# DLRM tower: context rows carried through the pair-row moves, transposes spread over the lookups, last two tiles' h2 and y in spare PSUM, trimmed gram rows

A Trainium2 kernel in raw Bass, reviewed for correctness before it was run.

## The reference

~~~python
import numpy as np
import jax
import jax.numpy as jnp
def _softmax(x, axis=-1):
    return jax.nn.softmax(x, axis=axis)
def _gelu(x):
    return jax.nn.gelu(x, approximate=True)
def _silu(x):
    return jax.nn.silu(x)
def _sigmoid(x):
    return jax.nn.sigmoid(x)
def _layernorm(x, axis=-1, eps=1e-05):
    m = jnp.mean(x, axis=axis, keepdims=True)
    v = jnp.var(x, axis=axis, keepdims=True)
    return (x - m) / jnp.sqrt(v + eps)
def _scatter_add(tgt, idx, src, axis=0):
    return tgt.at[idx].add(src)
def _segment_sum(src, seg, n):
    return jax.ops.segment_sum(src, seg, n)
kernel_name = 'mk_dlrm_tower_d1_rec_r8_cc8c44'
def setup_inputs(seed: int=0):
    np.random.seed(seed)
    _w = jnp.asarray
    def _rec_inputs():
        import jax
        import jax.numpy as jnp
        _tk = jax.random.key(seed)
        dense_ctx = jax.random.normal(jax.random.fold_in(_tk, 190), (512, 16), jnp.float32)
        ids = jnp.stack([jax.random.randint(jax.random.fold_in(_tk, 200 + f), (512,), 0, v, jnp.int32) for f, v in enumerate([125000, 12500, 12500, 1250, 1000, 1250, 1000, 1000, 1000, 1250, 1250, 1000, 1000, 1250, 1250, 1000, 1250, 12500, 1250, 1250, 1000, 1000, 1250, 12500, 12500, 12500, 12500])], axis=1)
        tbl_0 = 0.05 * jax.random.normal(jax.random.fold_in(_tk, 500 + 0), (125000, 128), jnp.float32)
        tbl_1 = 0.05 * jax.random.normal(jax.random.fold_in(_tk, 500 + 1), (12500, 128), jnp.float32)
        tbl_2 = 0.05 * jax.random.normal(jax.random.fold_in(_tk, 500 + 2), (12500, 128), jnp.float32)
        tbl_3 = 0.05 * jax.random.normal(jax.random.fold_in(_tk, 500 + 3), (1250, 128), jnp.float32)
        tbl_4 = 0.05 * jax.random.normal(jax.random.fold_in(_tk, 500 + 4), (1000, 128), jnp.float32)
        tbl_5 = 0.05 * jax.random.normal(jax.random.fold_in(_tk, 500 + 5), (1250, 128), jnp.float32)
        tbl_6 = 0.05 * jax.random.normal(jax.random.fold_in(_tk, 500 + 6), (1000, 128), jnp.float32)
        tbl_7 = 0.05 * jax.random.normal(jax.random.fold_in(_tk, 500 + 7), (1000, 128), jnp.float32)
        tbl_8 = 0.05 * jax.random.normal(jax.random.fold_in(_tk, 500 + 8), (1000, 128), jnp.float32)
        tbl_9 = 0.05 * jax.random.normal(jax.random.fold_in(_tk, 500 + 9), (1250, 128), jnp.float32)
        tbl_10 = 0.05 * jax.random.normal(jax.random.fold_in(_tk, 500 + 10), (1250, 128), jnp.float32)
        tbl_11 = 0.05 * jax.random.normal(jax.random.fold_in(_tk, 500 + 11), (1000, 128), jnp.float32)
        tbl_12 = 0.05 * jax.random.normal(jax.random.fold_in(_tk, 500 + 12), (1000, 128), jnp.float32)
        tbl_13 = 0.05 * jax.random.normal(jax.random.fold_in(_tk, 500 + 13), (1250, 128), jnp.float32)
        tbl_14 = 0.05 * jax.random.normal(jax.random.fold_in(_tk, 500 + 14), (1250, 128), jnp.float32)
        tbl_15 = 0.05 * jax.random.normal(jax.random.fold_in(_tk, 500 + 15), (1000, 128), jnp.float32)
        tbl_16 = 0.05 * jax.random.normal(jax.random.fold_in(_tk, 500 + 16), (1250, 128), jnp.float32)
        tbl_17 = 0.05 * jax.random.normal(jax.random.fold_in(_tk, 500 + 17), (12500, 128), jnp.float32)
        tbl_18 = 0.05 * jax.random.normal(jax.random.fold_in(_tk, 500 + 18), (1250, 128), jnp.float32)
        tbl_19 = 0.05 * jax.random.normal(jax.random.fold_in(_tk, 500 + 19), (1250, 128), jnp.float32)
        tbl_20 = 0.05 * jax.random.normal(jax.random.fold_in(_tk, 500 + 20), (1000, 128), jnp.float32)
        tbl_21 = 0.05 * jax.random.normal(jax.random.fold_in(_tk, 500 + 21), (1000, 128), jnp.float32)
        tbl_22 = 0.05 * jax.random.normal(jax.random.fold_in(_tk, 500 + 22), (1250, 128), jnp.float32)
        tbl_23 = 0.05 * jax.random.normal(jax.random.fold_in(_tk, 500 + 23), (12500, 128), jnp.float32)
        tbl_24 = 0.05 * jax.random.normal(jax.random.fold_in(_tk, 500 + 24), (12500, 128), jnp.float32)
        tbl_25 = 0.05 * jax.random.normal(jax.random.fold_in(_tk, 500 + 25), (12500, 128), jnp.float32)
        tbl_26 = 0.05 * jax.random.normal(jax.random.fold_in(_tk, 500 + 26), (12500, 128), jnp.float32)
        _rk = jax.random.fold_in(_tk, 7)
        W_top1 = 0.0521996 * jax.random.normal(jax.random.fold_in(_tk, 801), (367, 512), jnp.float32)
        W_top2 = 0.0441942 * jax.random.normal(jax.random.fold_in(_tk, 802), (512, 256), jnp.float32)
        W_top3 = 0.0625 * jax.random.normal(jax.random.fold_in(_tk, 803), (256, 1), jnp.float32)
        b_top1 = jnp.zeros((512,), jnp.float32)
        b_top2 = jnp.zeros((256,), jnp.float32)
        return (dense_ctx, ids, tbl_0, tbl_1, tbl_2, tbl_3, tbl_4, tbl_5, tbl_6, tbl_7, tbl_8, tbl_9, tbl_10, tbl_11, tbl_12, tbl_13, tbl_14, tbl_15, tbl_16, tbl_17, tbl_18, tbl_19, tbl_20, tbl_21, tbl_22, tbl_23, tbl_24, tbl_25, tbl_26, W_top1, b_top1, W_top2, b_top2, W_top3)
    dense_ctx, ids, tbl_0, tbl_1, tbl_2, tbl_3, tbl_4, tbl_5, tbl_6, tbl_7, tbl_8, tbl_9, tbl_10, tbl_11, tbl_12, tbl_13, tbl_14, tbl_15, tbl_16, tbl_17, tbl_18, tbl_19, tbl_20, tbl_21, tbl_22, tbl_23, tbl_24, tbl_25, tbl_26, W_top1, b_top1, W_top2, b_top2, W_top3 = _rec_inputs()
    def _L0_rec_setup():
        import jax, jax.numpy as jnp
        import numpy as np
        def _tri_indices(num_feas):
            return np.array([i * num_feas + j for j in range(1, num_feas) for i in range(j)], dtype=np.int32)
        key = jax.random.key(seed)
        batch, num_feas, embed_dim = (2048, 27, 128)
        inputs = jax.random.normal(key, (batch, num_feas, embed_dim), dtype=jnp.float32)
        return {'inputs': inputs, 'num_feas': num_feas}
    _L0_rec_all = _L0_rec_setup()
    _L0_rec_in = {k: v for k, v in _L0_rec_all.items() if k in ()}
    del _L0_rec_all
    return {'dense_ctx': dense_ctx, 'ids': ids, 'tbl_0': tbl_0, 'tbl_1': tbl_1, 'tbl_2': tbl_2, 'tbl_3': tbl_3, 'tbl_4': tbl_4, 'tbl_5': tbl_5, 'tbl_6': tbl_6, 'tbl_7': tbl_7, 'tbl_8': tbl_8, 'tbl_9': tbl_9, 'tbl_10': tbl_10, 'tbl_11': tbl_11, 'tbl_12': tbl_12, 'tbl_13': tbl_13, 'tbl_14': tbl_14, 'tbl_15': tbl_15, 'tbl_16': tbl_16, 'tbl_17': tbl_17, 'tbl_18': tbl_18, 'tbl_19': tbl_19, 'tbl_20': tbl_20, 'tbl_21': tbl_21, 'tbl_22': tbl_22, 'tbl_23': tbl_23, 'tbl_24': tbl_24, 'tbl_25': tbl_25, 'tbl_26': tbl_26, 'W_top1': W_top1, 'b_top1': b_top1, 'W_top2': W_top2, 'b_top2': b_top2, 'W_top3': W_top3}
def reference(dense_ctx, ids, tbl_0, tbl_1, tbl_2, tbl_3, tbl_4, tbl_5, tbl_6, tbl_7, tbl_8, tbl_9, tbl_10, tbl_11, tbl_12, tbl_13, tbl_14, tbl_15, tbl_16, tbl_17, tbl_18, tbl_19, tbl_20, tbl_21, tbl_22, tbl_23, tbl_24, tbl_25, tbl_26, W_top1, b_top1, W_top2, b_top2, W_top3):
    import jax
    import jax.numpy as jnp
    def _L0_rec_ref(inputs, num_feas):
        import jax, jax.numpy as jnp
        import numpy as np
        def _tri_indices(num_feas):
            return np.array([i * num_feas + j for j in range(1, num_feas) for i in range(j)], dtype=np.int32)
        dot = jnp.einsum('bnd,bmd->bnm', inputs, inputs)
        idx = jnp.asarray(_tri_indices(num_feas))
        flat = dot.reshape(inputs.shape[0], num_feas * num_feas)
        return flat[:, idx]
    e = jnp.stack([tbl_0[ids[:, 0]], tbl_1[ids[:, 1]], tbl_2[ids[:, 2]], tbl_3[ids[:, 3]], tbl_4[ids[:, 4]], tbl_5[ids[:, 5]], tbl_6[ids[:, 6]], tbl_7[ids[:, 7]], tbl_8[ids[:, 8]], tbl_9[ids[:, 9]], tbl_10[ids[:, 10]], tbl_11[ids[:, 11]], tbl_12[ids[:, 12]], tbl_13[ids[:, 13]], tbl_14[ids[:, 14]], tbl_15[ids[:, 15]], tbl_16[ids[:, 16]], tbl_17[ids[:, 17]], tbl_18[ids[:, 18]], tbl_19[ids[:, 19]], tbl_20[ids[:, 20]], tbl_21[ids[:, 21]], tbl_22[ids[:, 22]], tbl_23[ids[:, 23]], tbl_24[ids[:, 24]], tbl_25[ids[:, 25]], tbl_26[ids[:, 26]]], axis=1)
    z = _L0_rec_ref(e, 27)
    z = z.reshape(z.shape[0], -1)
    h = jnp.concatenate([z, dense_ctx], axis=1)
    h = jnp.maximum(h @ W_top1 + b_top1, 0.0)
    h = jnp.maximum(h @ W_top2 + b_top2, 0.0)
    y = h @ W_top3
    return y
_drawn_inputs = setup_inputs
def setup_inputs(seed=0):
    import zlib
    import numpy as np
    out = dict(_drawn_inputs(seed))
    spreads = {'b_top1': (0.0, 0.1), 'b_top2': (0.0, 0.1)}
    factors = {}
    for name, (base, spread) in spreads.items():
        noise = np.random.default_rng([zlib.crc32(name.encode()), seed]).standard_normal(out[name].shape)
        drawn = base * np.exp(spread * noise) if base else spread * noise
        out[name] = jnp.asarray(drawn.astype(out[name].dtype))
    for name, factor in factors.items():
        out[name] = (out[name] * factor).astype(out[name].dtype)
    return out
~~~

## The kernel before

This version passed the check below.

~~~python
from contextlib import ExitStack
import concourse.bass as bass
from concourse import mybir
F32 = mybir.dt.float32
F32R = mybir.dt.float32r
I32 = mybir.dt.int32
ALU = mybir.AluOpType
ACT = mybir.ActivationFunctionType
P = 128
QUAD = 32
QUADS = P // QUAD
LOOKED_UP = [4, 6, 7, 8, 11, 12, 15, 20, 21]
ROWS_K = 125
def runs(features):
    out = []
    for n, f in enumerate(features):
        if out and out[-1][1] + out[-1][2] == f:
            out[-1][2] += 1
        else:
            out.append([n, f, 1])
    return out
def build_tower(nc, ids, ids_by_feature, dense_ctx_t, tables, W1, b1, W2, b2, W3, out):
    batch, FEATS = ids.shape
    D = tables[0].shape[1]
    TILES = batch // P
    CTX = dense_ctx_t.shape[0]
    H1, H2 = W2.shape
    H1C, H2C = H1 // P, H2 // P
    SLOTS = (FEATS - 1 + 1) // QUADS + 1
    MOVED_SLOTS = 3
    K_SLOTS = SLOTS - MOVED_SLOTS
    SHORT = QUADS * MOVED_SLOTS - 2
    GAP = QUAD - SHORT
    assert QUADS * 2 * MOVED_SLOTS - 2 <= GAP
    FIRST_SLOT = [1, 1, 0, 0]
    CTX_AT = QUADS * MOVED_SLOTS - 1
    assert CTX_AT + CTX <= QUAD
    gathered_features = [f for f in range(FEATS) if f not in LOOKED_UP]
    FGROUPS = [gathered_features[n:n + 4] for n in range(0, len(gathered_features), 4)]
    NFG = len(FGROUPS)
    NK = len(LOOKED_UP)
    CH = tables[LOOKED_UP[0]].shape[0] // ROWS_K
    SPRAY = 120
    RING = 3
    DVE_CH = CH - 1
    SG = QUADS
    UNITG = 8
    UNITS = P // (SG * UNITG)
    WIDTH = SG * (FEATS - 1)
    with ExitStack() as ctx:
        def sb(name, shape, dt=F32):
            return ctx.enter_context(nc.sbuf_tensor(name, shape, dt))
        def pb(name, shape):
            return ctx.enter_context(nc.psum_tensor(name, shape, F32))
        def sem(name):
            return ctx.enter_context(nc.semaphore(name))
        ids_sb = sb("ids_sb", [P, TILES, FEATS], I32)
        emb = sb("emb", [P, TILES, sum(map(len, FGROUPS)), D])
        embT = sb("embT", [P, TILES, P, QUAD])
        table = sb("table", [P, RING, CH, D])
        idrow = sb("idrow", [P, RING, batch], I32)
        idrel = sb("idrel", [P, 2, batch])
        hi = sb("hi", [P, 2, CH, D], F32R)
        lo = sb("lo", [P, 2, CH, D], F32R)
        onehot = sb("onehot", [P, 2, CH, batch], F32R)
        base_i = sb("base_i", [P, 1], I32)
        base_f = sb("base_f", [P, 1])
        pairs = sb("pairs", [P, 2, SLOTS, P])
        w1_sb = sb("w1_sb", [P, K_SLOTS, H1])
        w2_sb = sb("w2_sb", [P, H1C, H2])
        w3_sb = sb("w3_sb", [P, H2C])
        b1_sb = sb("b1_sb", [P, H1C])
        b2_sb = sb("b2_sb", [P, H2C])
        h1T = sb("h1T", [P, H1C, P])
        h2T = sb("h2T", [P, H2C, P])
        y_sb = sb("y_sb", [P, TILES])
        ident = sb("ident", [P, P])
        zero = sb("zero", [P, 1])
        chunk = sb("chunk", [P, 1])
        near = sb("near", [P, batch])
        tr_ps = pb("tr_ps", [P, 2, 4, P])
        gram_ps = pb("gram_ps", [P, 2, UNITG, P])
        acc = pb("acc", [P, 2, 4 * P])
        ids_loaded = sem("ids_loaded")
        table_loaded = [sem(f"table_loaded{r}") for r in range(RING)]
        gathered = [sem(f"gathered{g}") for g in range(NFG)]
        w1_zeroed = sem("w1_zeroed")
        zero_ready = sem("zero_ready")
        pads_zeroed = sem("pads_zeroed")
        ident_zero = sem("ident_zero")
        ident_ready = sem("ident_ready")
        base_i_ready = sem("base_i_ready")
        base_f_ready = sem("base_f_ready")
        idrel_ready = sem("idrel_ready")
        near_ready = sem("near_ready")
        chunk_ready = sem("chunk_ready")
        weights_loaded = sem("weights_loaded")
        w1_loaded = sem("w1_loaded")
        onehot_by_dve = sem("onehot_by_dve")
        onehot_by_act = sem("onehot_by_act")
        hi_ready = sem("hi_ready")
        lo_ready = sem("lo_ready")
        looked_up = sem("looked_up")
        vectors_out = sem("vectors_out")
        transposed = sem("transposed")
        embT_by = [sem("embT_by_dve"), sem("embT_by_act")]
        gram_done = sem("gram_done")
        pairs_by_dve = sem("pairs_by_dve")
        pairs_by_act = sem("pairs_by_act")
        rows_moved = sem("rows_moved")
        h1_done = sem("h1_done")
        relu1_by_act = sem("relu1_by_act")
        relu1_by_dve = sem("relu1_by_dve")
        h2_done = sem("h2_done")
        relu2_by_act = sem("relu2_by_act")
        relu2_by_dve = sem("relu2_by_dve")
        y_done = sem("y_done")
        y_copied = sem("y_copied")
        stored = sem("stored")
        def tr(t, groups):
            return [("transposes", t, g) for g in groups] if t < TILES else []
        STEPS = [("gram", 0, u) for u in range(UNITS)]
        for t in range(1, TILES):
            done = 0 if t == 1 else 2
            STEPS += tr(t, range(done, NFG)) + [("gram", t, 0), ("gram", t, 1)]
            if t < TILES - 1:
                STEPS += [("h1", t - 1, None), ("gram", t, 2)] + tr(t + 1, [0])
                STEPS += [("h2", t - 1, None), ("gram", t, 3)] + tr(t + 1, [1]) + [("y", t - 1, None)]
            else:
                STEPS += [("gram", t, 2), ("gram", t, 3)]
                STEPS += [(layer, n, None) for n in (t - 1, t) for layer in ("h1", "h2", "y")]
        MOVES = QUADS + 1
        def tr_index(t, g):
            return t * NFG + g
        block = ctx.enter_context(nc.Block())
        @block.sync
        def _(sp):
            def load_table(k):
                f, r = LOOKED_UP[k], k % RING
                if k >= RING:
                    sp.wait_ge(lo_ready, k - RING + 1)
                src = tables[f].rearrange("(k c) d -> k c d", c=CH)
                sp.dma_start(idrow[0:ROWS_K, r, :],
                             ids_by_feature[f].partition_broadcast(ROWS_K)).then_inc(table_loaded[r], 16)
                sp.dma_start(table[0:SPRAY, r, :, :], src[0:SPRAY, :, :]).then_inc(table_loaded[r], 16)
                sp.dma_start(table[SPRAY:ROWS_K, r, :, :], src[SPRAY:, :, :]).then_inc(table_loaded[r], 16)
            sp.dma_start(ids_sb[:, :, :], ids.rearrange("(p t) f -> p t f", t=TILES)).then_inc(ids_loaded, 16)
            for k in range(RING):
                load_table(k)
            sp.dma_start(b1_sb[:, :], b1).then_inc(weights_loaded, 16)
            sp.dma_start(b2_sb[:, :], b2).then_inc(weights_loaded, 16)
            sp.dma_start(w3_sb[:, :], W3).then_inc(weights_loaded, 16)
            for k in range(RING, NK):
                load_table(k)
            sp.wait_ge(w1_zeroed, 1)
            row = 0
            for j in range(1, FEATS):
                a, q = divmod(j + 1, QUADS)
                at = QUAD * q + (GAP if a < MOVED_SLOTS else 0)
                sp.dma_start(w1_sb[at:at + j, a if a < MOVED_SLOTS else a - MOVED_SLOTS, :],
                             W1[row:row + j, :]).then_inc(w1_loaded, 16)
                row += j
            sp.dma_start(w1_sb[CTX_AT:CTX_AT + CTX, 0, :], W1[row:row + CTX, :]).then_inc(w1_loaded, 16)
            sp.dma_start(w2_sb[:, :, :], W2.rearrange("(c k) n -> k c n", k=P)).then_inc(weights_loaded, 16)
            for t in range(TILES):
                sp.wait_ge(pairs_by_dve, UNITS * (t + 1))
                sp.wait_ge(pairs_by_act, UNITS * (t + 1))
                if t > 0:
                    sp.wait_ge(rows_moved, 16 * MOVES * t)
                for q in range(QUADS):
                    sp.dma_start(pairs[QUAD * q + GAP:QUAD * (q + 1), t % 2, FIRST_SLOT[q] + MOVED_SLOTS:2 * MOVED_SLOTS, :],
                                 pairs[QUAD * q:QUAD * q + SHORT, t % 2, FIRST_SLOT[q]:MOVED_SLOTS, :],
                                 ).then_inc(rows_moved, 16)
                sp.dma_start(pairs[CTX_AT:CTX_AT + CTX, t % 2, MOVED_SLOTS, :],
                             dense_ctx_t[:, t, :]).then_inc(rows_moved, 16)
            sp.wait_ge(y_copied, 1)
            sp.dma_start(out.rearrange("(p t) o -> p (t o)", t=TILES), y_sb[:, :]).then_inc(stored, 16)
            sp.wait_ge(stored, 16)
        @block.gpsimd
        def _(pool):
            nc.gpsimd.iota(base_i[:, :], pattern=[[0, 1]], base=0, channel_multiplier=-CH).then_inc(base_i_ready, 1)
            nc.gpsimd.memset(ident[:, :], 0.0).then_inc(ident_zero, 1)
            pool.wait_ge(ident_zero, 1)
            nc.gpsimd.affine_select(out=ident[:, :], in_=ident[:, :], compare_op=ALU.not_equal, fill=1.0,
                                    base=0, pattern=[[-1, P]], channel_multiplier=1).then_inc(ident_ready, 1)
            pool.wait_ge(ids_loaded, 16)
            for t in range(TILES):
                n = 0
                for g, group in enumerate(FGROUPS):
                    if t > 0:
                        pool.wait_ge(gathered[g], 16 * len(group) * t)
                    for f in group:
                        pool.indirect_dma_start(emb[:, t, n, :], None, tables[f],
                                                bass.IndirectOffsetOnAxis(ids_sb[:, t, f:f + 1], 0),
                                                ).then_inc(gathered[g], 16)
                        n += 1
        @block.tensor
        def _(pe):
            def transposes(t, g):
                n = tr_index(t, g)
                pe.wait_ge(gathered[g], 16 * len(FGROUPS[g]) * (t + 1))
                if n >= 2:
                    pe.wait_ge(embT_by[n % 2], n // 2)
                first = sum(map(len, FGROUPS[:g]))
                for k in range(len(FGROUPS[g])):
                    last = nc.tensor.transpose(tr_ps[:, n % 2, k, :], emb[:, t, first + k, :], ident[:, :])
                last.then_inc(transposed, 1)
            def look_up(k):
                b = k % 2
                pe.wait_ge(hi_ready, k + 1)
                if k >= 2:
                    pe.wait_ge(vectors_out, k - 1)
                for c in range(CH):
                    if c < DVE_CH:
                        pe.wait_ge(onehot_by_dve, DVE_CH * k + c + 1)
                    else:
                        pe.wait_ge(onehot_by_act, k + 1)
                    nc.tensor.matmul(acc[:, b, :], hi[0:ROWS_K, b, c, :], onehot[0:ROWS_K, b, c, :],
                                     start=(c == 0), stop=False)
                pe.wait_ge(lo_ready, k + 1)
                for c in range(CH):
                    last = nc.tensor.matmul(acc[:, b, :], lo[0:ROWS_K, b, c, :], onehot[0:ROWS_K, b, c, :],
                                            start=False, stop=(c == CH - 1))
                last.then_inc(looked_up, 1)
            def gram(t, n):
                if n == 0:
                    groups = tr_index(t + 1, 0)
                    pe.wait_ge(embT_by[0], -(-groups // 2))
                    pe.wait_ge(embT_by[1], groups // 2)
                u = UNITS * t + n
                if u >= 2:
                    pe.wait_ge(pairs_by_dve, u - 1)
                    pe.wait_ge(pairs_by_act, u - 1)
                for g in range(UNITG):
                    p0 = SG * (UNITG * n + g)
                    last = nc.tensor.matmul(gram_ps[:, u % 2, g, 0:WIDTH], embT[:, t, p0:p0 + SG, :],
                                            embT[:, t, p0:p0 + SG, 1:FEATS], start=True, stop=True)
                last.then_inc(gram_done, 1)
            def h1(t):
                pe.wait_ge(pairs_by_dve, UNITS * (t + 1))
                pe.wait_ge(pairs_by_act, UNITS * (t + 1))
                pe.wait_ge(w1_loaded, 16 * FEATS)
                pe.wait_ge(rows_moved, 16 * MOVES * (t + 1))
                for n in range(H1C):
                    for a in range(K_SLOTS):
                        last = nc.tensor.matmul(acc[:, n // 2, P * (n % 2):P * (n % 2 + 1)],
                                                w1_sb[:, a, P * n:P * (n + 1)], pairs[:, t % 2, a + MOVED_SLOTS, :],
                                                start=(a == 0), stop=(a == K_SLOTS - 1))
                    if n % 2 == 1:
                        last.then_inc(h1_done, 1)
            def h2(t):
                pe.wait_ge(weights_loaded, 16 * 4)
                pe.wait_ge(relu1_by_act, t + 1)
                pe.wait_ge(relu1_by_dve, t + 1)
                for m in range(H2C):
                    for c in range(H1C):
                        last = nc.tensor.matmul(acc[:, m, 2 * P:3 * P], w2_sb[:, c, P * m:P * (m + 1)], h1T[:, c, :],
                                                start=(c == 0), stop=(c == H1C - 1))
                    last.then_inc(h2_done, 1)
            def y(t):
                pe.wait_ge(relu2_by_act, t + 1)
                pe.wait_ge(relu2_by_dve, t + 1)
                for m in range(H2C):
                    last = nc.tensor.matmul(acc[:, 1, 3 * P + t:3 * P + t + 1], h2T[:, m, :], w3_sb[:, m:m + 1],
                                            start=(m == 0), stop=(m == H2C - 1))
                last.then_inc(y_done, 1)
            pe.wait_ge(ident_ready, 1)
            for k in range(NK):
                if k >= NK - NFG:
                    transposes(0, k - (NK - NFG))
                look_up(k)
            pe.wait_ge(vectors_out, NK)
            pe.wait_ge(pads_zeroed, 1)
            for kind, t, arg in STEPS:
                if kind == "transposes":
                    transposes(t, arg)
                elif kind == "gram":
                    gram(t, arg)
                elif kind == "h1":
                    h1(t)
                elif kind == "h2":
                    h2(t)
                else:
                    y(t)
        def move_pairs(copy, t, n, s):
            view = gram_ps[QUAD * s:QUAD * (s + 1), (UNITS * t + n) % 2, :, :]
            p0 = SG * UNITG * n
            for q in range(QUADS):
                a = FIRST_SLOT[q]
                col = (FEATS - 1) * s + QUADS * a + q - 2
                src = view[:, :, col:col + QUADS * (SLOTS - 1 - a) + 1:QUADS]
                dst = pairs[QUAD * q:QUAD * (q + 1), t % 2, a:SLOTS, p0 + s:p0 + SG * UNITG:SG]
                last = copy(dst.rearrange("r a g -> r g a"), src)
            return last
        def move_vectors(copy, t, g):
            for k, f, n in runs(FGROUPS[g]):
                last = copy(embT[:, t, :, f:f + n],
                            tr_ps[:, tr_index(t, g) % 2, k:k + n, :].rearrange("d f p -> d p f"))
            return last
        @block.vector
        def _(dve):
            def transposes(t, g):
                if tr_index(t, g) % 2 == 0:
                    dve.wait_ge(transposed, tr_index(t, g) + 1)
                    move_vectors(nc.vector.tensor_copy, t, g).then_inc(embT_by[0], 1)
            nc.vector.memset(zero[:, :], 0.0).then_inc(zero_ready, 1)
            nc.vector.memset(chunk[:, :], -float(CH - 1)).then_inc(chunk_ready, 1)
            dve.wait_ge(base_i_ready, 1)
            nc.vector.tensor_copy(base_f[:, :], base_i[:, :]).then_inc(base_f_ready, 1)
            nc.vector.memset(w1_sb[:, :, :], 0.0).then_inc(w1_zeroed, 1)
            for k in range(NK):
                r, b = k % RING, k % 2
                dve.wait_ge(idrel_ready, k + 1)
                if k >= 2:
                    dve.wait_ge(looked_up, k - 1)
                for c in range(DVE_CH):
                    nc.vector.tensor_scalar(onehot[0:ROWS_K, b, c, :], idrel[0:ROWS_K, b, :], float(c), None,
                                            ALU.is_equal).then_inc(onehot_by_dve, 1)
                dve.wait_ge(hi_ready, k + 1)
                nc.vector.tensor_tensor(lo[0:ROWS_K, b, :, :], table[0:ROWS_K, r, :, :], hi[0:ROWS_K, b, :, :],
                                        ALU.subtract).then_inc(lo_ready, 1)
                if k > NK - NFG:
                    transposes(0, k - 1 - (NK - NFG))
            transposes(0, NFG - 1)
            for kind, t, arg in STEPS:
                if kind == "transposes":
                    transposes(t, arg)
                elif kind == "gram":
                    if t >= 2 and arg == 0:
                        dve.wait_ge(h1_done, 2 * (t - 1))
                    dve.wait_ge(gram_done, UNITS * t + arg + 1)
                    for s in (0, 1):
                        last = move_pairs(nc.vector.tensor_copy, t, arg, s)
                    last.then_inc(pairs_by_dve, 1)
                elif kind == "h1":
                    dve.wait_ge(weights_loaded, 16 * 4)
                    dve.wait_ge(h1_done, 2 * t + 2)
                    for n in (2, 3):
                        last = nc.vector.tensor_scalar(h1T[:, n, :], acc[:, 1, P * (n % 2):P * (n % 2 + 1)],
                                                       b1_sb[:, n:n + 1], 0.0, ALU.add, ALU.max)
                    last.then_inc(relu1_by_dve, 1)
                elif kind == "h2":
                    dve.wait_ge(h2_done, 2 * t + 2)
                    nc.vector.tensor_scalar(h2T[:, 1, :], acc[:, 1, 2 * P:3 * P], b2_sb[:, 1:2], 0.0,
                                            ALU.add, ALU.max).then_inc(relu2_by_dve, 1)
            dve.wait_ge(y_done, TILES)
            nc.vector.tensor_copy(y_sb[:, :], acc[:, 1, 3 * P:3 * P + TILES]).then_inc(y_copied, 1)
        @block.scalar
        def _(act):
            def transposes(t, g):
                if tr_index(t, g) % 2 == 1:
                    act.wait_ge(transposed, tr_index(t, g) + 1)
                    move_vectors(nc.scalar.copy, t, g).then_inc(embT_by[1], 1)
            def vectors(k):
                act.wait_ge(looked_up, k + 1)
                nc.scalar.copy(embT[:, :, :, LOOKED_UP[k]],
                               acc[:, k % 2, :].rearrange("d (t p) -> d t p", t=TILES)).then_inc(vectors_out, 1)
            act.wait_ge(base_f_ready, 1)
            for k in range(NK):
                r, b = k % RING, k % 2
                act.wait_ge(table_loaded[r], 16 * 3 * (k // RING + 1))
                if k >= 2:
                    act.wait_ge(looked_up, k - 1)
                nc.scalar.activation(idrel[0:ROWS_K, b, :], idrow[0:ROWS_K, r, :], ACT.Identity,
                                     bias=base_f[0:ROWS_K, :]).then_inc(idrel_ready, 1)
                nc.scalar.copy(hi[0:ROWS_K, b, :, :], table[0:ROWS_K, r, :, :]).then_inc(hi_ready, 1)
                act.wait_ge(idrel_ready, k + 1)
                act.wait_ge(chunk_ready, 1)
                nc.scalar.activation(near[0:ROWS_K, :], idrel[0:ROWS_K, b, :], ACT.Square,
                                     bias=chunk[0:ROWS_K, :]).then_inc(near_ready, 1)
                act.wait_ge(near_ready, k + 1)
                nc.scalar.activation(onehot[0:ROWS_K, b, CH - 1, :], near[0:ROWS_K, :], ACT.Relu,
                                     bias=1.0, scale=-1.0).then_inc(onehot_by_act, 1)
                if k == 0:
                    act.wait_ge(zero_ready, 1)
                    pads = embT[:, :, :, FEATS:QUAD].rearrange("d t p f -> d (t p) f")
                    nc.scalar.copy(pads, zero[:, :].unsqueeze(2).to_broadcast(list(pads.shape))).then_inc(pads_zeroed, 1)
                if k >= 1:
                    vectors(k - 1)
                if k > NK - NFG:
                    transposes(0, k - 1 - (NK - NFG))
            transposes(0, NFG - 1)
            vectors(NK - 1)
            for kind, t, arg in STEPS:
                if kind == "transposes":
                    transposes(t, arg)
                elif kind == "gram":
                    if t >= 2 and arg == 0:
                        act.wait_ge(h1_done, 2 * (t - 1))
                    act.wait_ge(gram_done, UNITS * t + arg + 1)
                    for s in (2, 3):
                        last = move_pairs(nc.scalar.copy, t, arg, s)
                    last.then_inc(pairs_by_act, 1)
                elif kind == "h1":
                    act.wait_ge(weights_loaded, 16 * 4)
                    act.wait_ge(h1_done, 2 * t + 1)
                    for n in (0, 1):
                        last = nc.scalar.activation(h1T[:, n, :], acc[:, 0, P * n:P * (n + 1)], ACT.Relu,
                                                    bias=b1_sb[:, n:n + 1])
                    last.then_inc(relu1_by_act, 1)
                elif kind == "h2":
                    act.wait_ge(h2_done, 2 * t + 1)
                    nc.scalar.activation(h2T[:, 0, :], acc[:, 0, 2 * P:3 * P], ACT.Relu,
                                         bias=b2_sb[:, 0:1]).then_inc(relu2_by_act, 1)
def kernel(**inputs):
    import numpy as np
    import concourse.bacc as bacc
    from concourse.bass_utils import run_bass_kernel_spmd
    ids, ctx = inputs["ids"], inputs["dense_ctx"]
    tiles = ids.shape[0] // P
    laid = {
        "ids": ids,
        "ids_by_feature": ids.reshape(P, tiles, -1).transpose(2, 1, 0).reshape(-1, ids.shape[0]),
        "ctx_t": ctx.reshape(P, tiles, -1).transpose(2, 1, 0),
        "W1": inputs["W_top1"],
        "b1": inputs["b_top1"].reshape(-1, P).T,
        "W2": inputs["W_top2"],
        "b2": inputs["b_top2"].reshape(-1, P).T,
        "W3": inputs["W_top3"].reshape(-1, P).T,
    }
    feats = ids.shape[1]
    for f in range(feats):
        laid[f"tbl_{f}"] = inputs[f"tbl_{f}"]
    nc = bacc.Bacc("TRN2", target_bir_lowering=False, num_devices=1)
    arrays, aps = {}, {}
    for name, a in laid.items():
        a = np.ascontiguousarray(a)
        arrays[f"in_{name}"] = a
        aps[name] = nc.dram_tensor(f"in_{name}", a.shape, mybir.dt.from_np(a.dtype), kind="ExternalInput").ap()
    out = nc.dram_tensor("out_y", (ids.shape[0], 1), F32, kind="ExternalOutput").ap()
    build_tower(nc, aps["ids"], aps["ids_by_feature"], aps["ctx_t"], [aps[f"tbl_{f}"] for f in range(feats)],
                aps["W1"], aps["b1"], aps["W2"], aps["b2"], aps["W3"], out)
    r = run_bass_kernel_spmd(nc, [arrays], core_ids=[0])
    return r.results[0]["out_y"]
~~~

## The change

The change shortens the serial parts of the tower. The dense context is preloaded into slot 0 of `pairs`, which quadrants 0 and 1 leave free, so the existing row moves carry it into place. Transposes of tile 0 and part of tile 1 are interleaved with the table lookups. The last two tiles' h2 and y results go into the then-idle `gram_ps` banks, so the final layers overlap. Gram products leave out rows 123–127, pair copies cover only the 27 real features per quadrant, the zero fills move to other engines, and a dummy Square warms the activation table early.

~~~diff
--- before.py
+++ after.py
@@ -32,10 +32,10 @@
     SHORT = QUADS * MOVED_SLOTS - 2
     GAP = QUAD - SHORT
     assert QUADS * 2 * MOVED_SLOTS - 2 <= GAP
     FIRST_SLOT = [1, 1, 0, 0]
-    CTX_AT = QUADS * MOVED_SLOTS - 1
-    assert CTX_AT + CTX <= QUAD
+    CTX_ROWS = CTX // 2
+    assert CTX_ROWS <= SHORT
     gathered_features = [f for f in range(FEATS) if f not in LOOKED_UP]
     FGROUPS = [gathered_features[n:n + 4] for n in range(0, len(gathered_features), 4)]
     NFG = len(FGROUPS)
     NK = len(LOOKED_UP)
@@ -46,8 +46,9 @@
     SG = QUADS
     UNITG = 8
     UNITS = P // (SG * UNITG)
     WIDTH = SG * (FEATS - 1)
+    ROWS = QUAD * (SG - 1) + FEATS
     with ExitStack() as ctx:
         def sb(name, shape, dt=F32):
             return ctx.enter_context(nc.sbuf_tensor(name, shape, dt))
         def pb(name, shape):
@@ -74,9 +75,9 @@
         h1T = sb("h1T", [P, H1C, P])
         h2T = sb("h2T", [P, H2C, P])
         y_sb = sb("y_sb", [P, TILES])
         ident = sb("ident", [P, P])
-        zero = sb("zero", [P, 1])
+        warm = sb("warm", [P, 1])
         chunk = sb("chunk", [P, 1])
         near = sb("near", [P, batch])
         tr_ps = pb("tr_ps", [P, 2, 4, P])
         gram_ps = pb("gram_ps", [P, 2, UNITG, P])
@@ -84,9 +85,8 @@
         ids_loaded = sem("ids_loaded")
         table_loaded = [sem(f"table_loaded{r}") for r in range(RING)]
         gathered = [sem(f"gathered{g}") for g in range(NFG)]
         w1_zeroed = sem("w1_zeroed")
-        zero_ready = sem("zero_ready")
         pads_zeroed = sem("pads_zeroed")
         ident_zero = sem("ident_zero")
         ident_ready = sem("ident_ready")
         base_i_ready = sem("base_i_ready")
@@ -107,8 +107,10 @@
         gram_done = sem("gram_done")
         pairs_by_dve = sem("pairs_by_dve")
         pairs_by_act = sem("pairs_by_act")
         rows_moved = sem("rows_moved")
+        pairs_zeroed = sem("pairs_zeroed")
+        ctx_loaded = sem("ctx_loaded")
         h1_done = sem("h1_done")
         relu1_by_act = sem("relu1_by_act")
         relu1_by_dve = sem("relu1_by_dve")
         h2_done = sem("h2_done")
@@ -118,21 +120,26 @@
         y_copied = sem("y_copied")
         stored = sem("stored")
         def tr(t, groups):
             return [("transposes", t, g) for g in groups] if t < TILES else []
-        STEPS = [("gram", 0, u) for u in range(UNITS)]
-        for t in range(1, TILES):
-            done = 0 if t == 1 else 2
-            STEPS += tr(t, range(done, NFG)) + [("gram", t, 0), ("gram", t, 1)]
-            if t < TILES - 1:
-                STEPS += [("h1", t - 1, None), ("gram", t, 2)] + tr(t + 1, [0])
-                STEPS += [("h2", t - 1, None), ("gram", t, 3)] + tr(t + 1, [1]) + [("y", t - 1, None)]
-            else:
-                STEPS += [("gram", t, 2), ("gram", t, 3)]
-                STEPS += [(layer, n, None) for n in (t - 1, t) for layer in ("h1", "h2", "y")]
-        MOVES = QUADS + 1
+        STEPS = tr(1, range(NK - 1 - NFG, NFG - 1)) + [("gram", 0, 0), ("gram", 0, 1)]
+        STEPS += tr(1, [NFG - 1]) + [("gram", 0, 2), ("gram", 0, 3)]
+        for t in range(1, TILES - 1):
+            STEPS += [("gram", t, 0), ("gram", t, 1)] + tr(t + 1, [0]) + [("gram", t, 2), ("h1", t - 1, None)]
+            STEPS += tr(t + 1, [1]) + [("h2", t - 1, None), ("gram", t, 3)] + tr(t + 1, [2]) + [("y", t - 1, None)]
+            STEPS += tr(t + 1, range(3, NFG))
+        t = TILES - 1
+        STEPS += [("gram", t, u) for u in range(UNITS)]
+        STEPS += [("h1", t - 1, None), ("h2", t - 1, None), ("h1", t, None), ("y", t - 1, None),
+                  ("h2", t, None), ("y", t, None)]
+        MOVES = QUADS
+        IN_LOOKUPS = [(0, g) for g in range(NFG)] + [(1, g) for g in range(NK - 1 - NFG)]
         def tr_index(t, g):
             return t * NFG + g
+        def h2_ps(t, m):
+            return acc[:, m, 2 * P:3 * P] if t < TILES - 2 else gram_ps[:, 0, 4 * m, :]
+        def y_ps(t):
+            return acc[:, 1, 3 * P + t:3 * P + t + 1] if t < TILES - 2 else gram_ps[:, 1, 0, t:t + 1]
         block = ctx.enter_context(nc.Block())
         @block.sync
         def _(sp):
             def load_table(k):
@@ -146,8 +153,12 @@
                 sp.dma_start(table[SPRAY:ROWS_K, r, :, :], src[SPRAY:, :, :]).then_inc(table_loaded[r], 16)
             sp.dma_start(ids_sb[:, :, :], ids.rearrange("(p t) f -> p t f", t=TILES)).then_inc(ids_loaded, 16)
             for k in range(RING):
                 load_table(k)
+            def load_context(t):
+                for q in range(2):
+                    sp.dma_start(pairs[QUAD * q:QUAD * q + CTX_ROWS, t % 2, 0, :],
+                                 dense_ctx_t[CTX_ROWS * q:CTX_ROWS * (q + 1), t, :]).then_inc(ctx_loaded, 16)
             sp.dma_start(b1_sb[:, :], b1).then_inc(weights_loaded, 16)
             sp.dma_start(b2_sb[:, :], b2).then_inc(weights_loaded, 16)
             sp.dma_start(w3_sb[:, :], W3).then_inc(weights_loaded, 16)
             for k in range(RING, NK):
@@ -159,22 +170,27 @@
                 at = QUAD * q + (GAP if a < MOVED_SLOTS else 0)
                 sp.dma_start(w1_sb[at:at + j, a if a < MOVED_SLOTS else a - MOVED_SLOTS, :],
                              W1[row:row + j, :]).then_inc(w1_loaded, 16)
                 row += j
-            sp.dma_start(w1_sb[CTX_AT:CTX_AT + CTX, 0, :], W1[row:row + CTX, :]).then_inc(w1_loaded, 16)
+            for q in range(2):
+                sp.dma_start(w1_sb[QUAD * q + GAP:QUAD * q + GAP + CTX_ROWS, 0, :],
+                             W1[row:row + CTX_ROWS, :]).then_inc(w1_loaded, 16)
+                row += CTX_ROWS
             sp.dma_start(w2_sb[:, :, :], W2.rearrange("(c k) n -> k c n", k=P)).then_inc(weights_loaded, 16)
+            sp.wait_ge(pairs_zeroed, 1)
+            load_context(0)
+            load_context(1)
             for t in range(TILES):
                 sp.wait_ge(pairs_by_dve, UNITS * (t + 1))
                 sp.wait_ge(pairs_by_act, UNITS * (t + 1))
-                if t > 0:
-                    sp.wait_ge(rows_moved, 16 * MOVES * t)
+                sp.wait_ge(ctx_loaded, 16 * 2 * min(t + 2, TILES))
                 for q in range(QUADS):
-                    sp.dma_start(pairs[QUAD * q + GAP:QUAD * (q + 1), t % 2, FIRST_SLOT[q] + MOVED_SLOTS:2 * MOVED_SLOTS, :],
-                                 pairs[QUAD * q:QUAD * q + SHORT, t % 2, FIRST_SLOT[q]:MOVED_SLOTS, :],
-                                 ).then_inc(rows_moved, 16)
-                sp.dma_start(pairs[CTX_AT:CTX_AT + CTX, t % 2, MOVED_SLOTS, :],
-                             dense_ctx_t[:, t, :]).then_inc(rows_moved, 16)
-            sp.wait_ge(y_copied, 1)
+                    sp.dma_start(pairs[QUAD * q + GAP:QUAD * (q + 1), t % 2, MOVED_SLOTS:2 * MOVED_SLOTS, :],
+                                 pairs[QUAD * q:QUAD * q + SHORT, t % 2, 0:MOVED_SLOTS, :]).then_inc(rows_moved, 16)
+                if t + 2 < TILES:
+                    sp.wait_ge(rows_moved, 16 * MOVES * (t + 1))
+                    load_context(t + 2)
+            sp.wait_ge(y_copied, 2)
             sp.dma_start(out.rearrange("(p t) o -> p (t o)", t=TILES), y_sb[:, :]).then_inc(stored, 16)
             sp.wait_ge(stored, 16)
         @block.gpsimd
         def _(pool):
@@ -182,8 +198,9 @@
             nc.gpsimd.memset(ident[:, :], 0.0).then_inc(ident_zero, 1)
             pool.wait_ge(ident_zero, 1)
             nc.gpsimd.affine_select(out=ident[:, :], in_=ident[:, :], compare_op=ALU.not_equal, fill=1.0,
                                     base=0, pattern=[[-1, P]], channel_multiplier=1).then_inc(ident_ready, 1)
+            nc.gpsimd.memset(w1_sb[:, :, :], 0.0).then_inc(w1_zeroed, 1)
             pool.wait_ge(ids_loaded, 16)
             for t in range(TILES):
                 n = 0
                 for g, group in enumerate(FGROUPS):
@@ -230,17 +247,18 @@
                 u = UNITS * t + n
                 if u >= 2:
                     pe.wait_ge(pairs_by_dve, u - 1)
                     pe.wait_ge(pairs_by_act, u - 1)
+                vectors = embT[:, t, :, :].rearrange("d p f -> d (p f)")
                 for g in range(UNITG):
                     p0 = SG * (UNITG * n + g)
-                    last = nc.tensor.matmul(gram_ps[:, u % 2, g, 0:WIDTH], embT[:, t, p0:p0 + SG, :],
+                    last = nc.tensor.matmul(gram_ps[0:ROWS, u % 2, g, 0:WIDTH], vectors[:, QUAD * p0:QUAD * p0 + ROWS],
                                             embT[:, t, p0:p0 + SG, 1:FEATS], start=True, stop=True)
                 last.then_inc(gram_done, 1)
             def h1(t):
                 pe.wait_ge(pairs_by_dve, UNITS * (t + 1))
                 pe.wait_ge(pairs_by_act, UNITS * (t + 1))
-                pe.wait_ge(w1_loaded, 16 * FEATS)
+                pe.wait_ge(w1_loaded, 16 * (FEATS + 1))
                 pe.wait_ge(rows_moved, 16 * MOVES * (t + 1))
                 for n in range(H1C):
                     for a in range(K_SLOTS):
                         last = nc.tensor.matmul(acc[:, n // 2, P * (n % 2):P * (n % 2 + 1)],
@@ -251,24 +269,27 @@
             def h2(t):
                 pe.wait_ge(weights_loaded, 16 * 4)
                 pe.wait_ge(relu1_by_act, t + 1)
                 pe.wait_ge(relu1_by_dve, t + 1)
+                if t >= TILES - 2:
+                    pe.wait_ge(pairs_by_dve, UNITS * TILES)
+                    pe.wait_ge(pairs_by_act, UNITS * TILES)
                 for m in range(H2C):
                     for c in range(H1C):
-                        last = nc.tensor.matmul(acc[:, m, 2 * P:3 * P], w2_sb[:, c, P * m:P * (m + 1)], h1T[:, c, :],
+                        last = nc.tensor.matmul(h2_ps(t, m), w2_sb[:, c, P * m:P * (m + 1)], h1T[:, c, :],
                                                 start=(c == 0), stop=(c == H1C - 1))
                     last.then_inc(h2_done, 1)
             def y(t):
                 pe.wait_ge(relu2_by_act, t + 1)
                 pe.wait_ge(relu2_by_dve, t + 1)
                 for m in range(H2C):
-                    last = nc.tensor.matmul(acc[:, 1, 3 * P + t:3 * P + t + 1], h2T[:, m, :], w3_sb[:, m:m + 1],
+                    last = nc.tensor.matmul(y_ps(t), h2T[:, m, :], w3_sb[:, m:m + 1],
                                             start=(m == 0), stop=(m == H2C - 1))
                 last.then_inc(y_done, 1)
             pe.wait_ge(ident_ready, 1)
             for k in range(NK):
-                if k >= NK - NFG:
-                    transposes(0, k - (NK - NFG))
+                if k >= 1:
+                    transposes(*IN_LOOKUPS[k - 1])
                 look_up(k)
             pe.wait_ge(vectors_out, NK)
             pe.wait_ge(pads_zeroed, 1)
             for kind, t, arg in STEPS:
@@ -282,15 +303,15 @@
                     h2(t)
                 else:
                     y(t)
         def move_pairs(copy, t, n, s):
-            view = gram_ps[QUAD * s:QUAD * (s + 1), (UNITS * t + n) % 2, :, :]
+            view = gram_ps[QUAD * s:QUAD * s + FEATS, (UNITS * t + n) % 2, :, :]
             p0 = SG * UNITG * n
             for q in range(QUADS):
                 a = FIRST_SLOT[q]
                 col = (FEATS - 1) * s + QUADS * a + q - 2
                 src = view[:, :, col:col + QUADS * (SLOTS - 1 - a) + 1:QUADS]
-                dst = pairs[QUAD * q:QUAD * (q + 1), t % 2, a:SLOTS, p0 + s:p0 + SG * UNITG:SG]
+                dst = pairs[QUAD * q:QUAD * q + FEATS, t % 2, a:SLOTS, p0 + s:p0 + SG * UNITG:SG]
                 last = copy(dst.rearrange("r a g -> r g a"), src)
             return last
         def move_vectors(copy, t, g):
             for k, f, n in runs(FGROUPS[g]):
@@ -302,13 +323,14 @@
             def transposes(t, g):
                 if tr_index(t, g) % 2 == 0:
                     dve.wait_ge(transposed, tr_index(t, g) + 1)
                     move_vectors(nc.vector.tensor_copy, t, g).then_inc(embT_by[0], 1)
-            nc.vector.memset(zero[:, :], 0.0).then_inc(zero_ready, 1)
             nc.vector.memset(chunk[:, :], -float(CH - 1)).then_inc(chunk_ready, 1)
             dve.wait_ge(base_i_ready, 1)
             nc.vector.tensor_copy(base_f[:, :], base_i[:, :]).then_inc(base_f_ready, 1)
-            nc.vector.memset(w1_sb[:, :, :], 0.0).then_inc(w1_zeroed, 1)
+            nc.vector.memset(pairs[:, :, 0, :], 0.0)
+            nc.vector.memset(pairs[:, :, SLOTS - 1, :], 0.0).then_inc(pairs_zeroed, 1)
+            nc.vector.memset(embT[:, :, :, FEATS:QUAD], 0.0).then_inc(pads_zeroed, 1)
             for k in range(NK):
                 r, b = k % RING, k % 2
                 dve.wait_ge(idrel_ready, k + 1)
                 if k >= 2:
@@ -318,11 +340,11 @@
                                             ALU.is_equal).then_inc(onehot_by_dve, 1)
                 dve.wait_ge(hi_ready, k + 1)
                 nc.vector.tensor_tensor(lo[0:ROWS_K, b, :, :], table[0:ROWS_K, r, :, :], hi[0:ROWS_K, b, :, :],
                                         ALU.subtract).then_inc(lo_ready, 1)
-                if k > NK - NFG:
-                    transposes(0, k - 1 - (NK - NFG))
-            transposes(0, NFG - 1)
+                if k >= 2:
+                    transposes(*IN_LOOKUPS[k - 2])
+            transposes(*IN_LOOKUPS[NK - 2])
             for kind, t, arg in STEPS:
                 if kind == "transposes":
                     transposes(t, arg)
                 elif kind == "gram":
@@ -340,12 +362,14 @@
                                                        b1_sb[:, n:n + 1], 0.0, ALU.add, ALU.max)
                     last.then_inc(relu1_by_dve, 1)
                 elif kind == "h2":
                     dve.wait_ge(h2_done, 2 * t + 2)
-                    nc.vector.tensor_scalar(h2T[:, 1, :], acc[:, 1, 2 * P:3 * P], b2_sb[:, 1:2], 0.0,
+                    nc.vector.tensor_scalar(h2T[:, 1, :], h2_ps(t, 1), b2_sb[:, 1:2], 0.0,
                                             ALU.add, ALU.max).then_inc(relu2_by_dve, 1)
             dve.wait_ge(y_done, TILES)
-            nc.vector.tensor_copy(y_sb[:, :], acc[:, 1, 3 * P:3 * P + TILES]).then_inc(y_copied, 1)
+            n = TILES - 2
+            nc.vector.tensor_copy(y_sb[:, n:TILES], gram_ps[:, 1, 0, n:TILES]).then_inc(y_copied, 1)
+            nc.vector.tensor_copy(y_sb[:, 0:n], acc[:, 1, 3 * P:3 * P + n]).then_inc(y_copied, 1)
         @block.scalar
         def _(act):
             def transposes(t, g):
                 if tr_index(t, g) % 2 == 1:
@@ -354,8 +378,10 @@
             def vectors(k):
                 act.wait_ge(looked_up, k + 1)
                 nc.scalar.copy(embT[:, :, :, LOOKED_UP[k]],
                                acc[:, k % 2, :].rearrange("d (t p) -> d t p", t=TILES)).then_inc(vectors_out, 1)
+            act.wait_ge(chunk_ready, 1)
+            nc.scalar.activation(warm[:, :], chunk[:, :], ACT.Square)
             act.wait_ge(base_f_ready, 1)
             for k in range(NK):
                 r, b = k % RING, k % 2
                 act.wait_ge(table_loaded[r], 16 * 3 * (k // RING + 1))
@@ -364,23 +390,18 @@
                 nc.scalar.activation(idrel[0:ROWS_K, b, :], idrow[0:ROWS_K, r, :], ACT.Identity,
                                      bias=base_f[0:ROWS_K, :]).then_inc(idrel_ready, 1)
                 nc.scalar.copy(hi[0:ROWS_K, b, :, :], table[0:ROWS_K, r, :, :]).then_inc(hi_ready, 1)
                 act.wait_ge(idrel_ready, k + 1)
-                act.wait_ge(chunk_ready, 1)
                 nc.scalar.activation(near[0:ROWS_K, :], idrel[0:ROWS_K, b, :], ACT.Square,
                                      bias=chunk[0:ROWS_K, :]).then_inc(near_ready, 1)
                 act.wait_ge(near_ready, k + 1)
                 nc.scalar.activation(onehot[0:ROWS_K, b, CH - 1, :], near[0:ROWS_K, :], ACT.Relu,
                                      bias=1.0, scale=-1.0).then_inc(onehot_by_act, 1)
-                if k == 0:
-                    act.wait_ge(zero_ready, 1)
-                    pads = embT[:, :, :, FEATS:QUAD].rearrange("d t p f -> d (t p) f")
-                    nc.scalar.copy(pads, zero[:, :].unsqueeze(2).to_broadcast(list(pads.shape))).then_inc(pads_zeroed, 1)
                 if k >= 1:
                     vectors(k - 1)
-                if k > NK - NFG:
-                    transposes(0, k - 1 - (NK - NFG))
-            transposes(0, NFG - 1)
+                if k >= 2:
+                    transposes(*IN_LOOKUPS[k - 2])
+            transposes(*IN_LOOKUPS[NK - 2])
             vectors(NK - 1)
             for kind, t, arg in STEPS:
                 if kind == "transposes":
                     transposes(t, arg)
@@ -399,9 +420,9 @@
                                                     bias=b1_sb[:, n:n + 1])
                     last.then_inc(relu1_by_act, 1)
                 elif kind == "h2":
                     act.wait_ge(h2_done, 2 * t + 1)
-                    nc.scalar.activation(h2T[:, 0, :], acc[:, 0, 2 * P:3 * P], ACT.Relu,
+                    nc.scalar.activation(h2T[:, 0, :], h2_ps(t, 0), ACT.Relu,
                                          bias=b2_sb[:, 0:1]).then_inc(relu2_by_act, 1)
 def kernel(**inputs):
     import numpy as np
     import concourse.bacc as bacc
~~~

## The check

The check is the build for the chip, then a run in the instruction-level simulator with its race detector on. The run must end, and the outputs must be finite and agree with the reference within bounds. The ways it can end:

A. it passes
B. a data race: two accesses to the same memory (SBUF, PSUM or DRAM) that nothing orders, a PSUM bank conflict among them
C. a semaphore race: a wait that different increments can meet, or an increment or clear that is not ordered with a wait and can change what the wait sees
D. deadlock or hang: instructions wait on each other for ever, whether the build finds the cycle, the simulator stops, or the run times out
E. NaN or inf turns up in an output or on the way
F. wrong values: finite, but they differ from the reference by more than the check allows
G. a read of memory that was never written or still holds another tile's data, or an access out of bounds
H. the build refuses the kernel: no space, an operand or instruction that the hardware rules do not allow, or a check of the builder such as low-precision accumulation
I. the chip stops the program with an error

## The review, before the run

The constants are TILES=4, SLOTS=7, K_SLOTS=4, SHORT=10, GAP=22, NFG=5, NK=9, UNITS=4, ROWS=123, MOVES=4.

**Layout and uninitialised reads: safe.** Context occupies rows 0–7 of slot 0 in quadrants 0 and 1, where `FIRST_SLOT` is 1, so no pair copy lands there. The move puts it at rows 22–29 of slot 3, matching `w1_sb[QUAD * q + GAP:...]`. Rows 8–9 of slot 0 and rows 27–31 of slot 6 come from the two `pairs` memsets. Rows 27–31 of slots 3–5 come from the moves. Gram rows 123–127 are no longer written, and `QUAD * s + FEATS` stops at 123, so they are not read.

**Zero fills: safe.** `pairs_zeroed` precedes `load_context(0)`. `pads_zeroed` follows the `pairs` memsets on the Vector engine and gates the first gram, which also orders ACT's pair copies. `w1_zeroed` now comes from Pool, and SP still waits on it.

**Transposes: safe.** `IN_LOOKUPS` has 5+3=8 entries, and STEPS continues with indices 8 to 19 in order. PE issues entry n before lookup n+1, and DVE or ACT drains it at the end of trip n+2. The `embT_by[n % 2] >= n // 2` wait therefore refers to work already reachable. No cycle is visible. Each `tr_ps` half is one bank.

**PSUM reuse: safe.** `h2(2)` waits for both `pairs_by` counters at 16 before writing `gram_ps`. Its two outputs sit in different banks, so ACT's read of m=0 does not meet PE's write of m=1. `h2(3)` follows `y(2)`, which waits for `relu2 >= 3`. `h1(3)` reuses `acc` after `h2(2)` waited for `relu1 >= 3`. The h1T and h2T overwrites are ordered by later increments of the in-order PE. A later `y` start clears written-bits, not the finished columns.

**Other counts.** `w1_loaded` gets 26+2=28 increments of 16, matching `FEATS + 1`. `weights_loaded` gets 4 and `y_copied` gets 2. `ctx_loaded` is waited at 64, 96, 128, 128, and each value is the total issued so far.

**`rows_moved`: least trustworthy.** Each tile issues four DMAs of 16, and `h1(t)` waits for `16 * MOVES * (t + 1)`. The old code had SP wait for all earlier moves before each new set (`if t > 0: sp.wait_ge(rows_moved, 16 * MOVES * t)`). The new code waits only inside `if t + 2 < TILES:`.

- t=0: SP waits for 64 before the t=1 moves.
- t=1: SP waits for 128 before the t=2 moves.
- t=2: `4 < 4` is false, so no wait for 192 stands before the t=3 moves.

The t=3 moves wait only for `pairs_by_*` at 16 and `ctx_loaded` at 128. Both can hold while t=2 moves are in flight. `gram(3, n)` does not depend on `rows_moved`, and DVE and ACT process all four of those units before `h1(2)`. The only consumer of 192 is PE in `h1(2)`, after `gram(3, 3)` in its stream, and nothing in the t=3 issue path depends on that wait.

So 192 can be reached by t=3 increments standing in for missing t=2 ones, for example 128 + 48 + 16. Sharing the SP queue does not help. The Trainium skill's page "DMA: Bandwidth & Descriptors" says completion is not FIFO per issuing engine, and that two in-flight DMAs on one semaphore can satisfy a wait early.

By timing, the t=2 moves should finish long before four more gram units do, so values would come out right in a run. A detector that works from ordering should still object. The surviving `gathered[g]` wait in Pool, which protects no data, shows the same discipline. The main doubt is whether the detector treats DMAs of one queue as ordered.

**Numerics.** The arithmetic is unchanged, and the zeroed weight rows meet finite data.

**Build.** The 123-column stationary slice is contiguous and the memset patterns are small. SBUF use barely changes.

Chances: A 26%, B 5%, C 60%, D 2%, E 1%, F 2%, G 2%, H 2%, I 0%.

Forecast: C

## The result

The version failed with a semaphore race.

~~~text
SemaphoreRace: SP (I-154) increments semaphore 132:rows_moved from 192 to 208 and is not ordered after PE (I-996)'s wait for it >= 192, which can be met by SP (I-147) (incremented it to 144), SP (I-148) (incremented it to 160), SP (I-149) (incremented it to 176), SP (I-150) (incremented it to 192) and also by SP (I-148) (incremented it to 160), SP (I-149) (incremented it to 176), SP (I-150) (incremented it to 192) and this update: on hardware the wait may pass after either.
~~~

## The repair

A later version passed the same check. Against the failing version:

~~~diff
--- before.py
+++ after.py
@@ -107,7 +107,7 @@
         gram_done = sem("gram_done")
         pairs_by_dve = sem("pairs_by_dve")
         pairs_by_act = sem("pairs_by_act")
-        rows_moved = sem("rows_moved")
+        rows_moved = [sem("rows_moved0"), sem("rows_moved1")]
         pairs_zeroed = sem("pairs_zeroed")
         ctx_loaded = sem("ctx_loaded")
         h1_done = sem("h1_done")
@@ -185,9 +185,9 @@
                 sp.wait_ge(ctx_loaded, 16 * 2 * min(t + 2, TILES))
                 for q in range(QUADS):
                     sp.dma_start(pairs[QUAD * q + GAP:QUAD * (q + 1), t % 2, MOVED_SLOTS:2 * MOVED_SLOTS, :],
-                                 pairs[QUAD * q:QUAD * q + SHORT, t % 2, 0:MOVED_SLOTS, :]).then_inc(rows_moved, 16)
+                                 pairs[QUAD * q:QUAD * q + SHORT, t % 2, 0:MOVED_SLOTS, :]).then_inc(rows_moved[t % 2], 16)
                 if t + 2 < TILES:
-                    sp.wait_ge(rows_moved, 16 * MOVES * (t + 1))
+                    sp.wait_ge(rows_moved[t % 2], 16 * MOVES * (t // 2 + 1))
                     load_context(t + 2)
             sp.wait_ge(y_copied, 2)
             sp.dma_start(out.rearrange("(p t) o -> p (t o)", t=TILES), y_sb[:, :]).then_inc(stored, 16)
@@ -258,7 +258,7 @@
                 pe.wait_ge(pairs_by_dve, UNITS * (t + 1))
                 pe.wait_ge(pairs_by_act, UNITS * (t + 1))
                 pe.wait_ge(w1_loaded, 16 * (FEATS + 1))
-                pe.wait_ge(rows_moved, 16 * MOVES * (t + 1))
+                pe.wait_ge(rows_moved[t % 2], 16 * MOVES * (t // 2 + 1))
                 for n in range(H1C):
                     for a in range(K_SLOTS):
                         last = nc.tensor.matmul(acc[:, n // 2, P * (n % 2):P * (n % 2 + 1)],
~~~

## Why

`rows_moved` counts the DMAs that move pair rows inside `pairs`. With `QUADS = 4` and `MOVES = QUADS`, each tile issues four moves of 16. Tile 0 therefore ends at 64, tile 1 at 128, tile 2 at 192 and tile 3 at 256. PE's `h1(t)` waits with `pe.wait_ge(rows_moved, 16 * MOVES * (t + 1))`, so a wait for 192 is the one in `h1(2)`.

The message fits these counts. The updates to 144, 160, 176 and 192 are increments 9 to 12, which are the four moves of t=2. The update from 192 to 208 is increment 13, the first move of t=3.

The fault is a missing wait on SP between those two sets. The old loop had `if t > 0: sp.wait_ge(rows_moved, 16 * MOVES * t)`, which drained all earlier moves before each new set. The change keeps a drain only under `if t + 2 < TILES:`, where it protects the context reload.

With `TILES = 4` this gives a wait for 64 at t=0 and for 128 at t=1. At t=2 the test is `4 < 4`, so no wait for 192 precedes the t=3 moves.

What remains before the t=3 moves is `pairs_by_dve` and `pairs_by_act` at 16, and `ctx_loaded` at 128. None of these depends on a t=2 move having finished. STEPS places all four `gram(3, u)` units before `h1(2)`, so DVE and ACT can finish them, and SP can issue the t=3 moves, before PE's wait is met.

The value 192 can then be made in more than one way. One is 128 plus all four t=2 moves. Another is 128 plus three t=2 moves plus one t=3 move. The message lists these two, the second with I-147 missing and "this update" in its place. Lying on the same SP queue did not count as an order.

The repair gives each half of the double buffer its own semaphore: `rows_moved = [sem("rows_moved0"), sem("rows_moved1")]`, indexed by `t % 2` in the move, in SP's wait and in PE's wait. The threshold becomes `16 * MOVES * (t // 2 + 1)`, since each semaphore sees every second tile.

- Semaphore 0 gets t=0 and t=2. SP waits for 64 on it at t=0, so no t=2 increment can stand in for a t=0 one.
- Semaphore 1 gets t=1 and t=3. SP waits for 64 on it at t=1, so t=3 cannot stand in for t=1.
- `h1(2)` now waits for 128 on semaphore 0, which only t=0 and t=2 feed. The t=3 moves cannot touch it.

This is a cure and not a silencing: the wait that guards tile 2's rows can now be met only once all four of tile 2's moves have completed. The t=2 and t=3 moves may still be in flight together, which is harmless because they use different `t % 2` halves of `pairs`.

All three hunks of the repair belong to this one change. No other part of the large edit had to move for the check to pass. Restoring the unconditional drain, so that SP waits for 192 before the t=3 moves, should also remove the ambiguity, at the cost of serialising the two sets (not run).

The evidence does not show what values the failing version would have produced.

## On a chip

It could do harm: the Trainium skill's page "DMA: Bandwidth & Descriptors" says completion is not FIFO per issuing engine, and that two in-flight DMAs sharing a semaphore have let a wait pass while data was still stale on trn2. Here `h1(2)` could then read rows of `pairs` left from tile 0 and give wrong values without an error. By the code, four gram units of tile 3 lie between the two sets of moves, so it would probably be rare; no chip run is shown.

## The review in hindsight

The review named the fault and chose the right letter. The deciding step was to evaluate SP's drain for every trip and compare it with the removed line: "t=2: `4 < 4` is false, so no wait for 192 stands before the t=3 moves." It then asked whether anything else ordered the t=3 moves after the t=2 ones, found that DVE and ACT finish tile 3's gram units before `h1(2)`, and wrote the very sum the tool reported, "128 + 48 + 16".

It left open "whether the detector treats DMAs of one queue as ordered"; the run answers that it did not take the increments of these DMAs on one semaphore as ordered.

One statement rests on no line of code: "values would come out right in a run" is a timing guess, and the run stopped at the race without testing it.

The areas it marked safe are consistent with the repair, which touches only `rows_moved`.

## What to carry to other kernels

When a wait is moved under a condition to serve a new purpose, list the old purposes and evaluate the condition for the last trips, where it is false. For a counting semaphore fed by DMAs, check that every increment of the next set is issued only after the previous set's full count has been waited for; issue on one queue is not an order of completion. Where two sets should be in flight together, give each buffer half its own semaphore, recompute the thresholds per half, and make the same check between successive sets on each half's semaphore.
